# A change to a kernel

A Trainium2 kernel in raw Bass. Each change is traced through the code before it is run; then its result is given, and at the end why.

## The inputs

From the reference program:

~~~python
kernel_name = 'mk_gnn_preln_d2_gnn_r8_4cfd62'
~~~

The reference program's inputs, by name, type and shape:

~~~text
x: float32 [6250, 128]
src: int32 [200000]
dst: int32 [200000]
edge_attr_64: float32 [200000, 64]
edge_weight: float32 [200000]
L0_gnn_We1: float32 [64, 128]
L0_gnn_be1: float32 [128]
L0_gnn_We2: float32 [128, 128]
L0_gnn_be2: float32 [128]
L0_gnn_Wt: float32 [1, 128]
L0_gnn_bt: float32 [128]
L0_gnn_Wn1: float32 [256, 128]
L0_gnn_bn1: float32 [128]
L0_gnn_Wn2: float32 [128, 128]
L0_gnn_bn2: float32 [128]
L1_gnn_W1: float32 [128, 128]
L1_gnn_b1: float32 [128]
L1_gnn_W2: float32 [128, 128]
L1_gnn_b2: float32 [128]
~~~

## The kernel

This version passes the check below. Parts that the changes do not touch are left out, as marked.

~~~python
from contextlib import ExitStack
import concourse.bass as bass
from concourse import mybir
F32 = mybir.dt.float32
F32R = mybir.dt.float32r
BF16 = mybir.dt.bfloat16
F16 = mybir.dt.float16
I32 = mybir.dt.int32
ALU = mybir.AluOpType
ACT = mybir.ActivationFunctionType
AX = mybir.AxisListType
P = 128
D = 128
K_EDGE = 64
N_NODES = 6250
N_EDGES = 200000
EPS = 1e-5
NT = -(-N_NODES // P)
GT = 7
NG = NT // GT
N_PAD = NT * P
assert NG * GT == NT
TB = 4
BLK = TB * P
RING = 4
NPAIR = -(-N_EDGES // (2 * BLK * RING)) * RING
NBODY = NPAIR // RING
NB = 2 * NPAIR
NTILE = NB * TB
E_PAD = NTILE * P
W_LOG2 = 6
W = 1 << W_LOG2
ACC = N_PAD + W
NBP = 98
NBJ = NB // NBP
assert NBP * NBJ == NB
MAX_SWEEPS = N_PAD // W + 1
FULL_TILES = N_EDGES // P
TAIL = N_EDGES % P
assert TAIL in (0, 32, 64, 96)
CW = 10
CK = CW * NT
VTS = (8, 8, 6, 6, 6)
VT = max(VTS)
VH = VT // 2
CB = 5
NCB = 26
NWIN = CB * NCB
NH = NWIN // 2
C_NODES = NWIN * CW
assert CB > RING and NCB % 2 == 0 and CK <= 512 and NWIN % 2 == 0 and NH <= P and NCB < NBODY
ROUND = 1.5 * 2.0 ** 23
VISIT = 2048
MAX_VISITS = -(-NTILE // min(VTS))
assert len(VTS) == CB and all(v % 2 == 0 for v in VTS) and NTILE < VISIT and VISIT * (NTILE + 1) < 2 ** 24
NP3 = 3
def gnn_program(nc, x, ea, ew, src, src_tiles, dst_tiles, dst_blocks, We1, be1, We2, be2, Wt, bt, Wn1, bn1, Wn2, bn2,
                W1, b1, W2, b2, out):
    ctx = ExitStack()
    with ctx:
        def sb(name, shape, dt=F32):
            return ctx.enter_context(nc.sbuf_tensor(name, shape, dt))
        def sem(name):
            return ctx.enter_context(nc.semaphore(name))
        def dram(name, shape, dt=F32):
            return nc.dram_tensor(name, shape, dt, kind="Internal").ap()
        table0 = dram("table0", (N_PAD, D))
        table1 = dram("table1", (N_PAD, NP3 * D), BF16)
        base_d = dram("base_d", (NB,), I32)
        great_d = dram("great_d", (NB,), I32)
# ... lines 71 to 97 left out
        EC = E_PAD // P
        CROW = CB * CW
        HOT = VT * (P + CK) // 2
# ... lines 101 to 108 left out
        src_b, key = src_b_all[:, 0:NTILE], key_all[:, 0:NTILE]
        at = 2 * (NTILE + VT)
        src_t, rel_add = (arena[:, at + i * NTILE:at + (i + 1) * NTILE] for i in range(2))
        src_i = rel_add.bitcast(I32)
        c_sums = [arena[:, at + j * NT * CROW:at + (j + 1) * NT * CROW].rearrange("p (a n) -> p a n", a=NT) for j in (0, 1)]
        at += 2 * NT * CROW
        hot_src = arena[:, at:at + VT * P // 2].bitcast(BF16).rearrange("p (t c) -> p t c", t=VT)
        at += VT * P // 2
        hot_key = arena[:, at:at + VT * CK // 2].bitcast(BF16).rearrange("p (t c) -> p t c", t=VT)
        c_rows = sb("c_rows", [CROW, D])
        dst_t = sb("dst_t", [P, NTILE], I32)
# ... lines 120 to 128 left out
        win_low = sb("win_low", [P, 1])
        win_n = sb("win_n", [P, 5])
        win_i = sb("win_i", [P, 2], I32)
        win_row = sb("win_row", [1, NWIN], I32)
        win_off = sb("win_off", [P, NWIN])
        iota_b = sb("iota_b", [P, P], F16)
        iota_k = sb("iota_k", [P, CK], F16)
        zeros = sb("zeros", [1, CK], BF16)
        rel = sb("rel", [P, NTILE])
        idx = sb("idx", [P, RING, 2 * TB], I32)
        RROW = RING * 2 * TB * D
        big = sb("big", [P, RROW * NP3 // 2])
        assert RROW * NP3 // 2 == RROW + 2 * 2 * TB * D
        rows = big[:, 0:RROW].rearrange("p (u q t d) -> p u q t d", u=RING, q=2, t=TB)
        msg = big[:, RROW:RROW + 2 * 2 * TB * D].rearrange("p (m q t d) -> p m q t d", m=2, q=2, t=TB)
        rows1 = big[:, :].bitcast(BF16).rearrange("p (u q t i d) -> p u q t i d", u=RING, q=2, t=TB, i=NP3)
        parts = big[:, 0:2 * GT * D * NP3 // 2].bitcast(BF16).rearrange("p (s t i d) -> p s t i d", s=2, t=GT, i=NP3)
        left = big[:, GT * D * NP3:GT * D * NP3 + GT * D].rearrange("p (t d) -> p t d", t=GT)
        ef = sb("ef", [P, 2, BLK])
        half_at = RROW + 2 * TB * D - GT * D
        stages, stages2 = ([a[:, 0:GT * D].rearrange("p (t d) -> p t d", t=GT) for a in pair] for pair in (
            (big[:, RROW + 2 * TB * D:], big[:, half_at:]),
            (ef[:, :, :].rearrange("p q c -> p (q c)"), big[:, half_at - GT * D:])))
        assert NBJ * BLK + 2 * NB <= half_at - GT * D and GT * D * (NP3 + 1) <= RROW + 2 * TB * D
        dst_b = big[0:NBP, 0:NBJ * BLK].bitcast(I32).rearrange("p (j c) -> p j c", j=NBJ)
        cand_row, span_row = big[0:1, NBJ * BLK:NBJ * BLK + NB], big[0:1, NBJ * BLK + NB:NBJ * BLK + 2 * NB].bitcast(I32)
        nodes_flat = nodes[:, :, :].rearrange("p t d -> p (t d)")
        tleast_all, tgreat_all = (nodes_flat[:, i * NTILE:(i + 1) * NTILE].bitcast(I32) for i in (0, 1))
        meets, firsts = (nodes_flat[:, i * NTILE:(i + 1) * NTILE] for i in (2, 3))
        assert 4 * NTILE <= NT * D and NTILE == EC
        hot = sb("hot", [P, 2, 2, TB, W], F32R)
        hot1 = sb("hot1", [P, 2, TB, W], BF16)
        BANK = 512
        ps = ctx.enter_context(nc.psum_tensor("ps", [P, 8 * BANK], F32))
        p_hid = [ps[:, q * BANK:(q + 1) * BANK] for q in (0, 1)]
        p_iota = ps[:, 2 * BANK:2 * BANK + W]
        p_ef = [ps[:, q * BANK:(q + 1) * BANK] for q in (3, 4)]
        p_pre = [ps[:, q * BANK:(q + 1) * BANK] for q in (5, 6)]
        p_agg = ps[:, 7 * BANK:7 * BANK + 4 * W].rearrange("p (q s w) -> p q s w", q=2, s=2)
        p_iota1 = ps[:, 7 * BANK + 4 * W:7 * BANK + 5 * W]
        p_c = [ps[:, q * BANK:q * BANK + CK] for q in (0, 1)]
        p_cs = ps[0:CROW, 2 * BANK:2 * BANK + D]
        p_cst = ps[:, 3 * BANK:3 * BANK + CROW]
        p_turn, p_prod = ([ps[:, q * BANK:q * BANK + GT * D].rearrange("p (t d) -> p t d", t=GT) for q in pair]
                          for pair in ((0, 4), (2, 6)))
        ident = sb("ident", [P, P])
        x_loaded = [sem(f"x_loaded{g}") for g in range(NG)]
        params_loaded = sem("params_loaded")
        dst_loaded = sem("dst_loaded")
        dst_tiles_loaded = sem("dst_tiles_loaded")
        consts_made = sem("consts_made")
        base_made = sem("base_made")
        base_stored = sem("base_stored")
        base_loaded = sem("base_loaded")
        sweeps_made = sem("sweeps_made")
        dve_chain = sem("dve_chain")
        var_made = sem("var_made")
        root_made = sem("root_made")
        stats_made = sem("stats_made")
        normed = sem("normed")
        turned = sem("turned")
        stage2_made = sem("stage2_made")
        prod_made = sem("prod_made")
        nodes_made = sem("nodes_made")
        xh_made = sem("xh_made")
        table0_stored = sem("table0_stored")
        table1_stored = [sem(f"table1_stored{s}") for s in (0, 1)]
        ea_loaded = [sem(f"ea_loaded{u}") for u in range(RING)]
        ew_loaded = [sem(f"ew_loaded{u}") for u in range(RING)]
        idx_loaded = [sem(f"idx_loaded{u}") for u in range(RING)]
        gathered = [[sem(f"gathered{u}{q}") for q in (0, 1)] for u in range(RING)]
        hid_mm = sem("hid_mm")
        ef_mm = sem("ef_mm")
        pre_mm = sem("pre_mm")
        pairs_begun = sem("pairs_begun")
        agg_mm = sem("agg_mm")
        tw_made = sem("tw_made")
        hid_made = sem("hid_made")
        ef_made = sem("ef_made")
        pre_made = sem("pre_made")
        msg_made = sem("msg_made")
        acc_added = sem("acc_added")
        hot_made = sem("hot_made")
        rel_made = sem("rel_made")
        rel1_made = sem("rel1_made")
        windows_moved = sem("windows_moved")
        x1_stats = sem("x1_stats")
        out_chain = sem("out_chain")
        acc_staged = sem("acc_staged")
        counts_moved = sem("counts_moved")
        x1_chain = sem("x1_chain")
        acc_zeroed = sem("acc_zeroed")
        upd_mm = sem("upd_mm")
        x1_made = sem("x1_made")
        normed1 = sem("normed1")
        staged1 = sem("staged1")
        turned1 = sem("turned1")
        acc1_made = sem("acc1_made")
        idx1_loaded = [sem(f"idx1_loaded{u}") for u in range(RING)]
        gathered1 = [[sem(f"gathered1{u}{q}") for q in (0, 1)] for u in range(RING)]
        slot1_free = sem("slot1_free")
        hot1_made = sem("hot1_made")
        acc1_added = sem("acc1_added")
        tile_ends_loaded = sem("tile_ends_loaded")
        tile_up_made = sem("tile_up_made")
        win_made = sem("win_made")
        win_stored = sem("win_stored")
        win_loaded = sem("win_loaded")
        src_loaded = sem("src_loaded")
        c_hot = sem("c_hot")
        c_hot_free = sem("c_hot_free")
        turns_begun = sem("turns_begun")
        c_built = sem("c_built")
        c_moved = sem("c_moved")
        c_done = sem("c_done")
        c_staged = sem("c_staged")
        c_turned = sem("c_turned")
        parts_first = sem("parts_first")
        parts_chain = sem("parts_chain")
        parts_made = sem("parts_made")
        c_added = sem("c_added")
        hid2_mm = sem("hid2_mm")
        hid2_made = sem("hid2_made")
        out_mm = sem("out_mm")
        out_made = sem("out_made")
        out_stored = sem("out_stored")
        N_PARAMS = 16
        block = ctx.enter_context(nc.Block())
        def load_params(engine):
            return (engine.value_load(params[0:1, 0:1], min_val=1, max_val=MAX_SWEEPS),
                    engine.value_load(params[0:1, 1:2], min_val=0, max_val=NBODY - NCB - 1),
                    engine.value_load(params[0:1, 2:3], min_val=NCB + 1, max_val=MAX_SWEEPS * NBODY),
                    engine.value_load(params[0:1, 3:4], min_val=NCB + 1, max_val=NBODY))
        def body_at(start, b):
            return nc.s_assert_within(start + b, 0, NBODY - 1,
                                      skip_runtime_bounds_check_because="b ends at NBODY - start")
        def group(ap, g):
            return ap[:, bass.ds(g * GT, GT)]
        def acc_group(g, which=0):
            v = acc[:, which, 0:N_PAD].rearrange("f (p t) -> f t p", t=NT)
            return v[:, bass.ds(g * GT, GT), :]
        @block.sync
        def _(sp):
            sp.dma_start(dst_b, dst_blocks).then_inc(dst_loaded, 16)
            for g in range(NG):
                sp.dma_start(xs[:, g * GT:(g + 1) * GT, :],
                             x[:, g * GT * D:(g + 1) * GT * D].rearrange("p (t d) -> p t d", d=D))\
                  .then_inc(x_loaded[g], 16)
                if g == 0:
                    sp.dma_start(dst_t[:, :], dst_tiles).then_inc(dst_tiles_loaded, 16)
            for to, of in ((wn1a, Wn1[0:D, :]), (wn1b, Wn1[D:2 * D, :]), (we2, We2), (wn2, Wn2), (w1, W1), (w2, W2)):
                sp.dma_start(to[:, :], of).then_inc(params_loaded, 16)
            for q in (0, 1):
                sp.dma_start(we1[q * K_EDGE:(q + 1) * K_EDGE, :], We1).then_inc(params_loaded, 16)
            with nc.allow_non_contiguous_dma(reason="five columns"):
                for i, b in enumerate((be1, be2, bt, b1, Wt.rearrange("a p -> (a p)"))):
                    sp.dma_start(cols[:, i:i + 1], b.rearrange("(p a) -> p a", a=1)).then_inc(params_loaded, 16)
            for to, b in ((bn1_r, bn1), (bn2_r, bn2), (b2_r, b2)):
                sp.dma_start(to[:, :], b.rearrange("(a d) -> a d", a=1).to_broadcast([P, D])).then_inc(params_loaded, 16)
            sp.wait_ge(base_made, 2)
            sp.dma_start(base_d.rearrange("(p j) -> p j", j=NBJ), least[:, :]).then_inc(base_stored, 16)
            sp.dma_start(great_d.rearrange("(p j) -> p j", j=NBJ), great[:, :]).then_inc(base_stored, 16)
            sp.dma_start(tleast_d.rearrange("(p j) -> p j", p=NBP), tleast[:, :, :].rearrange("p j t -> p (j t)"))\
              .then_inc(base_stored, 16)
            sp.dma_start(tgreat_d.rearrange("(p j) -> p j", p=NBP), tgreat[:, :, :].rearrange("p j t -> p (j t)"))\
              .then_inc(base_stored, 16)
            sp.wait_ge(base_stored, 64)
            one_row = base_d.rearrange("(a n) -> a n", a=1)
            great_one = great_d.rearrange("(a n) -> a n", a=1)
            sp.dma_start(great_all[:, :], great_one.to_broadcast([P, NB])).then_inc(base_loaded, 16)
            sp.dma_start(base_all[:, :], one_row.to_broadcast([P, NB])).then_inc(base_loaded, 16)
            sp.wait_ge(sweeps_made, 1)
            sweeps, start, total, bodies = load_params(sp)
            t0 = table0.rearrange("(p t) d -> p t d", t=NT)
            with sp.Fori(0, NG) as g:
                sp.wait_ge(nodes_made, g + 1)
                sp.dma_start(t0[:, bass.ds(g * GT, GT), :], nodes[:, bass.ds(g * GT, GT), :]).then_inc(table0_stored, 16)
            sp.wait_ge(table0_stored, 16 * NG)
            for to, of in ((tleast_all, tleast_d), (tgreat_all, tgreat_d)):
                sp.dma_start(to[0:NH, :], of.rearrange("(a n) -> a n", a=1).to_broadcast([NH, NTILE]))\
                  .then_inc(tile_ends_loaded, 16)
            ew_v = ew.rearrange("p c -> (p c)").rearrange("(n c) -> n c", c=2 * BLK)
            def load_pair(at, b, u, first):
                pair = at * RING + u
                if not first:
                    for q in (0, 1):
                        sp.wait_ge(gathered[u][q], b * (16 * TB))
                sp.dma_start(idx[:, u, :], src[bass.ds(pair, 1), :, :].rearrange("a p t -> p (a t)"))\
                  .then_inc(idx_loaded[u], 16)
                if not first:
                    sp.wait_ge(hid_mm, b * (2 * RING) + (2 * u + 2 - 2 * RING))
                sp.dma_start(ea_s[:, u, :], ea[bass.ds(pair, 1), :, :].rearrange("a p c -> p (a c)"))\
                  .then_inc(ea_loaded[u], 16)
                if not first:
                    sp.wait_ge(ef_made, b * (2 * RING) + (2 * u + 2 - 2 * RING))
                sp.dma_start(tw[:, u, :, :].rearrange("p q c -> p (q c)"), ew_v[bass.ds(pair, 1), :].to_broadcast([P, 2 * BLK]))\
                  .then_inc(ew_loaded[u], 16)
            for u in range(RING):
                load_pair(0, 0, u, True)
            with sp.Fori(1, NBODY) as b:
                for u in range(RING):
                    load_pair(b, b, u, False)
            with sp.If(sweeps > 1):
                with sp.Fori(1, sweeps) as s:
                    with sp.Fori(0, NBODY) as b:
                        for u in range(RING):
                            load_pair(b, s * NBODY + b, u, False)
            sp.wait_ge(win_made, 2)
            for h in (0, 1):
                sp.dma_start(win_d[h * NH:(h + 1) * NH].rearrange("(p a) -> p a", a=1), win_i[0:NH, h:h + 1])\
                  .then_inc(win_stored, 16)
            sp.wait_ge(win_stored, 32)
            sp.dma_start(win_row[:, :], win_d.rearrange("(a n) -> a n", a=1)).then_inc(win_loaded, 16)
            sp.wait_ge(acc_added, sweeps * NB)
            sp.dma_start(count_n[:, :], acc[0:1, 1, 0:N_PAD].rearrange("a (p t) -> a p t", t=NT)).then_inc(counts_moved, 16)
            sp.dma_start(src_i, src_tiles).then_inc(src_loaded, 16)
            t1 = table1.rearrange("(p t) d -> p t d", t=NT)
            for g in range(NG):
                sp.wait_ge(parts_made, g + 1)
                sp.dma_start(t1[:, g * GT:(g + 1) * GT, :], parts[:, g % 2].rearrange("p t i d -> p t (i d)"))\
                  .then_inc(table1_stored[g % 2], 16)
            body = sp.alloc_register("body")
            sp.reg_mov(body, 0)
            with sp.Fori(0, sweeps) as s:
                with sp.Fori(0, bodies) as b:
                    done = sp.snap(body, min_val=0, max_val=MAX_SWEEPS * NBODY)
                    for u in range(RING):
                        pair = body_at(start, b) * RING + u
                        sp.wait_ge(slot1_free, done * RING + u + 1)
                        sp.dma_start(idx[:, u, :], src[bass.ds(pair, 1), :, :].rearrange("a p t -> p (a t)"))\
                          .then_inc(idx1_loaded[u], 16)
                    sp.reg_add(body, body, 1)
            ov = out.rearrange("p (t d) -> p t d", d=D)
            with sp.Fori(0, NG) as g:
                sp.wait_ge(out_made, g + 1)
                sp.dma_start(ov[:, bass.ds(g * GT, GT), :], xs[:, bass.ds(g * GT, GT), :]).then_inc(out_stored, 16)
            sp.wait_ge(out_stored, 16 * NG)
        @block.gpsimd
        def _(pool):
            pool.memset(ident[:, :], 0.0).then_inc(consts_made, 1)
            pool.memset(ones[:, :].bitcast(F32), 1.0).then_inc(consts_made, 1)
            pool.iota(iota_s[:, :], pattern=[[1, W]], base=0, channel_multiplier=0,
                      allow_small_or_imprecise_dtypes=True).then_inc(consts_made, 1)
            for to, pattern, base, step in ((iota_b, [[1, P]], 0, 0), (iota_k, [[1, CK]], 0, 0),
                                            (blk_up, [[1, NB]], 1, 0),
                                            (win_low, [[0, 1]], 0, CW), (win_off, [[CK, NWIN]], 0, 0)):
                pool.iota(to[:, :], pattern=pattern, base=base, channel_multiplier=step,
                          allow_small_or_imprecise_dtypes=True).then_inc(consts_made, 1)
            pool.memset(zeros[:, :], 0.0).then_inc(consts_made, 1)
            pool.wait_ge(consts_made, 9)
            pool.affine_select(out=ident[:, :], in_=ident[:, :], compare_op=ALU.not_equal, fill=1.0,
                               base=0, pattern=[[-1, P]], channel_multiplier=1).then_inc(consts_made, 1)
            pool.iota(tile_up, pattern=[[1, NTILE]], base=1, channel_multiplier=0,
                      allow_small_or_imprecise_dtypes=True).then_inc(tile_up_made, 1)
            pool.memset(acc[:, :, :], 0.0).then_inc(acc_zeroed, 1)
            pool.wait_ge(sweeps_made, 1)
            sweeps, start, total, bodies = load_params(pool)
            def gather_pair(table, to, u, landed):
                for q in (0, 1):
                    for t in range(TB):
                        at = q * TB + t
                        pool.indirect_dma_start(
                            to(u, q, t), None, table,
                            bass.IndirectOffsetOnAxis(ap=idx[:, u, at:at + 1], axis=0))\
                            .then_inc(landed[u][q], 16)
            def to_rows(u, q, t):
                return rows[:, u, q, t, :]
            def to_rows1(u, q, t):
                return rows1[:, u, q, t].rearrange("p i d -> p (i d)")
            pool.wait_ge(table0_stored, 16 * NG)
            for u in range(RING):
                pool.wait_ge(idx_loaded[u], 16)
                gather_pair(table0, to_rows, u, gathered)
            with pool.Fori(1, sweeps * NBODY) as b:
                for u in range(RING):
                    pool.wait_ge(pre_made, b * (2 * RING) + (2 * u + 2 - 2 * RING))
                    pool.wait_ge(idx_loaded[u], b * 16 + 16)
                    pool.sem_inc(pairs_begun, 1)
                    gather_pair(table0, to_rows, u, gathered)
            for g in range(NG):
                pool.wait_ge(normed1, g + 1)
                if g >= 2:
                    pool.wait_ge(turned1, g - 1)
                pool.tensor_copy((stages2[0], stages[0])[g % 2], nodes[:, g * GT:(g + 1) * GT, :]).then_inc(staged1, 1)
            for s in (0, 1):
                pool.wait_ge(table1_stored[s], 16 * ((NG + 1 - s) // 2))
            with pool.Fori(0, total) as b:
                for u in range(RING):
                    pool.wait_ge(slot1_free, b * RING + u + 1)
                    pool.wait_ge(idx1_loaded[u], b * 16 + 16)
                    pool.sem_inc(pairs_begun, 1)
                    gather_pair(table1, to_rows1, u, gathered1)
        @block.scalar
        def _(act):
            def root(which):
                act.wait_ge(var_made, which)
                act.activation(var[:, :], var[:, :], ACT.Sqrt).then_inc(root_made, 1)
            root(1)
            act.wait_ge(stats_made, 1)
            for g in range(NG):
                if g >= 2:
                    act.wait_ge(turned, g - 1)
                    act.wait_ge(xh_made, g - 1)
                for t in range(g * GT, (g + 1) * GT):
                    i = act.activation(stages[g % 2][:, t - g * GT, :], xs[:, t, :], ACT.Relu,
                                       bias=shift[:, t:t + 1], scale=rstd[:, t:t + 1])
                i.then_inc(normed, 1)
            act.wait_ge(sweeps_made, 1)
            sweeps, start, total, bodies = load_params(act)
            def hidden(q, n, first):
                act.wait_ge(hid_mm, n + (q + 1))
                if not first:
                    act.wait_ge(ef_mm, n + (q - 1))
                act.activation(hid[:, q, :], p_hid[q], ACT.Relu, bias=be1_c).then_inc(hid_made, 1)
            def weight(q, b, u):
                act.wait_ge(ew_loaded[u], b * 16 + 16)
                act.activation(tw[:, u, q, :], tw[:, u, q, :], ACT.Sigmoid, bias=bt_c, scale=wt_c).then_inc(tw_made, 1)
            def message(q, n, m):
                act.wait_ge(pre_made, n + (q + 1))
                v = msg[:, m, q, :, :].rearrange("p t d -> p (t d)")
                act.activation(v, v, ACT.Relu).then_inc(msg_made, 1)
            def pair_step(b, u, first):
                n = b * (2 * RING) + 2 * u
                for q in (0, 1):
                    hidden(q, n, first)
                for q in (0, 1):
                    weight(q, b, u)
                if not first:
                    for q in (0, 1):
                        message(q, n - 2, (u + 1) % 2)
            act.wait_ge(params_loaded, 16 * N_PARAMS)
            with act.Fori(0, sweeps) as s:
                for u in range(RING):
                    pair_step(s * NBODY, u, u == 0)
                with act.Fori(1, NBODY) as b:
                    for u in range(RING):
                        pair_step(s * NBODY + b, u, False)
                for q in (0, 1):
                    message(q, s * NB + (NB - 2), 1)
            act.wait_ge(acc_added, sweeps * NB)
            for g in range(NG):
                if g >= 2:
                    act.wait_ge(upd_mm, g - 1)
                act.activation(stages[g % 2], acc_group(g), ACT.Copy).then_inc(acc_staged, 1)
            root(2)
            act.wait_ge(stats_made, 2)
            for g in range(NG):
                for u in range(GT):
                    t = g * GT + u
                    i = act.activation(nodes[:, t, :],
                                       xs[:, t, :], ACT.Relu,
                                       bias=shift[:, t:t + 1], scale=rstd[:, t:t + 1])
                i.then_inc(normed1, 1)
                act.wait_ge(normed1, g + 1)
                if g >= 2:
                    act.wait_ge(table1_stored[g % 2], 16 * (g // 2))
                act.activation(parts[:, g % 2, :, 0, :], nodes[:, g * GT:(g + 1) * GT, :], ACT.Copy).then_inc(parts_first, 1)
            def move_windows(k, half, windows):
                for i in windows:
                    act.wait_ge(c_built, k * CB + i + 1)
                    act.activation(c_sums[half].rearrange("p a (i n) -> p i n a", i=CB)[:, i, :, :],
                                   p_c[(half * CB + i) % 2].rearrange("p (n a) -> p n a", a=NT), ACT.Copy).then_inc(c_moved, 1)
            def move_rows(batches):
                act.wait_ge(c_done, batches + 1)
                act.activation(c_rows[:, :], p_cs, ACT.Copy).then_inc(c_staged, 1)
# ... lines 494 to 512 left out
        def _(pe):
# ... lines 514 to 534 left out
            def hidden_products(b, u, n, first):
                pe.wait_ge(ea_loaded[u], b * 16 + 16)
                if not first:
                    pe.wait_ge(hid_made, n)
                for q in (0, 1):
                    k = slice(q * K_EDGE, (q + 1) * K_EDGE)
                    pe.matmul(p_hid[q], we1[k, :], ea_s[k, u, :], start=True, stop=True).then_inc(hid_mm, 1)
            def edge_products(n, first):
                for q in (0, 1):
                    pe.wait_ge(hid_made, n + (q + 1))
                    if not first:
                        pe.wait_ge(ef_made, n + (q - 1))
                    pe.matmul(p_ef[q], we2[:, :], hid[:, q, :], start=True, stop=True).then_inc(ef_mm, 1)
            def message_products(n, first):
                for q in (0, 1):
                    pe.wait_ge(ef_made, n + (q + 1))
                    if not first:
                        pe.wait_ge(pre_made, n + (q - 1))
                    for t in range(TB):
                        i = pe.matmul(p_pre[q][:, t * D:(t + 1) * D], ef[:, q, t * P:(t + 1) * P], wn1b[:, :],
                                      start=True, stop=True)
                    i.then_inc(pre_mm, 1)
# ... lines 557 to 569 left out
            def pair_step(b, u, since):
                n = b * (2 * RING) + 2 * u
                hidden_products(b, u, n, since == 0)
                if since >= 1:
                    message_products(n - 2, since == 1)
                if since >= 2:
                    aggregate(n - 4, u % 2, since == 2)
                edge_products(n, since == 0)
            pe.wait_ge(nodes_made, NG)
            with pe.Fori(0, sweeps) as s:
                for u in range(RING):
                    pair_step(s * NBODY, u, u)
                with pe.Fori(1, NBODY) as b:
                    for u in range(RING):
                        pair_step(s * NBODY + b, u, RING)
                message_products(s * NB + (NB - 2), False)
                aggregate(s * NB + (NB - 4), 0, False)
# ... lines 587 to 601 left out
            pe.wait_ge(acc1_made, NG)
            pe.sem_inc(slot1_free, RING)
            pe.sem_inc(c_done, 1)
            pe.sem_inc(c_staged, 1)
            def sum_rows(b, u):
                n = b * (2 * RING) + 2 * u
                pe.wait_ge(hot1_made, n + 2)
                for q in (0, 1):
                    pe.wait_ge(gathered1[u][q], b * (16 * TB) + 16 * TB)
                    for t in range(TB):
                        for p in range(NP3):
                            i = pe.matmul(p_agg[:, q, 0, :], rows1[:, u, q, t, p, :], hot1[:, q, t, :],
                                          start=(t == 0 and p == 0), stop=(t == TB - 1 and p == NP3 - 1))
                i.then_inc(slot1_free, 1)
# ... lines 616 to 635 left out
            def row_sums(batches, half, i):
                if i == 0:
                    pe.wait_ge(c_moved, batches * CB + 2)
                    pe.wait_ge(c_staged, batches)
                for a in range(cuts[i], cuts[i + 1]):
                    m = pe.matmul(p_cs, c_sums[half][:, a, :], nodes[:, a, :], start=(a == 0), stop=(a == NT - 1))
                if i == CB - 2:
                    m.then_inc(c_done, 1)
            def turn_rows(batches):
                pe.wait_ge(c_staged, batches + 1)
                pe.wait_ge(c_added, batches)
                pe.sem_inc(turns_begun, 1)
                pe.transpose(p_cst, c_rows[:, :], ident[0:CROW, 0:CROW]).then_inc(c_turned, 1)
            pe.wait_ge(win_loaded, 16)
            pe.wait_ge(normed1, NG)
            def batch(k, half, first):
                for i in range(CB):
                    if i < RING:
                        sum_rows(k, i)
                    if i == CB - 1 and not first:
                        turn_rows(k)
                    count_window(k, half, i)
                    if i < CB - 1 and not first:
                        row_sums(k, 1 - half, i)
# ... lines 660 to 688 left out
        def _(dve):
            step = [0]
            def chain(instruction):
                step[0] += 1
                return instruction.then_inc(dve_chain, 1)
            def settle():
                dve.wait_ge(dve_chain, step[0])
# ... lines 696 to 737 left out
            settle()
            chain(dve.tensor_scalar(cand_row, cand_row, 1.0, None, ALU.subtract))
            chain(dve.tensor_scalar(params[:, 0:1], params[:, 0:1], W_LOG2, None, ALU.logical_shift_right))
            settle()
            chain(dve.tensor_reduce(params[:, 1:2], cand_row, AX.X, ALU.min))
            chain(dve.tensor_scalar(params[:, 0:1], params[:, 0:1], 1, None, ALU.add))
            settle()
            chain(dve.tensor_scalar(params[:, 1:2], params[:, 1:2], 3, None, ALU.logical_shift_right))
            settle()
            chain(dve.tensor_scalar(params[:, 1:2], params[:, 1:2], NBODY - NCB - 1, None, ALU.min))
            settle()
            chain(dve.tensor_scalar(params[:, 3:4], params[:, 1:2], -1, NBODY, ALU.mult, ALU.add))
            settle()
            dve.tensor_tensor(params[:, 2:3], params[:, 3:4], params[:, 0:1], ALU.mult).then_inc(sweeps_made, 1)
            dve.wait_ge(params_loaded, 16 * N_PARAMS)
            bn1_g = bn1_r[:, :].rearrange("p (a d) -> p a d", a=1).to_broadcast([P, GT, D])
            for g in range(NG + 1):
                if g < NG:
                    x_g = xs[:, g * GT:(g + 1) * GT, :]
                    dve.wait_ge(normed, g + 1)
                    dve.tensor_tensor(x_g, x_g, stages[g % 2], ALU.add).then_inc(xh_made, 1)
                    dve.wait_ge(turned, g + 1)
                    if g >= 2:
                        dve.wait_ge(prod_made, g - 1)
                    dve.tensor_copy(stages2[g % 2], p_turn[g % 2]).then_inc(stage2_made, 1)
                m = g - 1
                if m >= 0:
                    dve.wait_ge(prod_made, m + 1)
                    dve.tensor_tensor(nodes[:, m * GT:(m + 1) * GT, :], p_prod[m % 2], bn1_g, ALU.add)\
                       .then_inc(nodes_made, 1)
            dve.wait_ge(sweeps_made, 1)
            sweeps, start, total, bodies = load_params(dve)
            dve.wait_ge(nodes_made, NG)
            chain(dve.tensor_copy(p_iota, iota_s[:, :]))
            def first_windows():
                chain(dve.tensor_copy(base_now[:, :], base_all[0:1, :]))
                chain(dve.tensor_tensor(rel[:, :].rearrange("p (n t) -> p n t", t=TB),
                                        dst_t[:, :].rearrange("p (n t) -> p n t", t=TB),
                                        base_all[:, :].rearrange("p (n a) -> p n a", a=1).to_broadcast([P, NB, TB]),
                                        ALU.subtract))
                settle()
                chain(dve.memset(rel[:, FULL_TILES + (TAIL > 0):NTILE], -float(2 * N_PAD)))
                if TAIL:
                    chain(dve.memset(rel[TAIL:P, FULL_TILES:FULL_TILES + 1], -float(2 * N_PAD)))
                settle()
            def next_windows(done, n):
                dve.tensor_scalar(rel[:, :], rel[:, :], float(W), None, ALU.subtract).then_inc(done, 1)
                dve.tensor_scalar(base_now[:, :], base_now[:, :], W, N_PAD, ALU.add, ALU.min).then_inc(done, 1)
                dve.wait_ge(done, n * 2 + 2)
                dve.sem_inc(windows_moved, 1)
            iota_t, iota1_t = (p.rearrange("p (a w) -> p a w", a=1).to_broadcast([P, TB, W]) for p in (p_iota, p_iota1))
            def one_hot(to, iota, b, u, q):
                at = b * (RING * 2 * TB) + (2 * u + q) * TB
                r = rel[:, bass.ds(at, TB)].rearrange("p (t a) -> p t a", a=1).to_broadcast([P, TB, W])
                return dve.tensor_tensor(to[:, q, :, :], iota, r, ALU.is_equal)
            dve.wait_ge(dst_tiles_loaded, 16)
            first_windows()
            dve.wait_ge(acc_zeroed, 1)
            chain(dve.memset(p_agg, 0.0))
            def window_base(blk):
                return dve.value_load(base_now[0:1, bass.ds(blk, 1)], min_val=0, max_val=N_PAD)
            def add_sums(total, blk, pairs):
                starts = [window_base(blk + q) for q in (0, 1)]
                dve.wait_ge(agg_mm, pairs)
                for q, at in enumerate(starts):
                    to = acc[:, :, bass.ds(at, W)]
                    dve.wait_ge(acc_added, total + q)
                    dve.tensor_tensor(to, p_agg[:, q, :, :], to, ALU.add).then_inc(acc_added, 1)
            def messages(n, s, b, u):
                for q in (0, 1):
                    dve.wait_ge(pre_mm, n + (q + 1))
                    dve.wait_ge(gathered[u][q], (s * NBODY + b) * (16 * TB) + 16 * TB)
                    dve.tensor_tensor(msg[:, u % 2, q, :, :].rearrange("p t d -> p (t d)"), p_pre[q],
                                      rows[:, u, q, :, :].rearrange("p t d -> p (t d)"), ALU.add)\
                       .then_inc(pre_made, 1)
                for q in (0, 1):
                    one_hot(hot[:, u % 2], iota_t, b, u, q).then_inc(hot_made, 1)
            def weigh(n, u):
                for q in (0, 1):
                    dve.wait_ge(ef_mm, n + (q + 1))
                    dve.wait_ge(tw_made, n + (q + 1))
                    dve.scalar_tensor_tensor(out=ef[:, q, :], in0=p_ef[q], scalar=be2_c, in1=tw[:, u, q, :],
                                             op0=ALU.add, op1=ALU.mult).then_inc(ef_made, 1)
            def pair_step(s, b, u, since):
                blk = b * (2 * RING) + 2 * u
                n = s * NB + blk
                if since >= 1:
                    messages(n - 2, s, b if u else b - 1, (u - 1) % RING)
                if since >= 2:
                    add_sums(n - 4, blk - 4, s * NPAIR + b * RING + (u - 1))
                weigh(n, u)
            def window_entries(h):
                w = slice(0, NH)
                low, high, first, last, n = (win_n[w, i:i + 1] for i in range(5))
                chain(dve.tensor_scalar(low, win_low[w, :], float(h * NH * CW), None, ALU.add))
                chain(dve.tensor_scalar(high, win_low[w, :], float(h * NH * CW + CW - 1), None, ALU.add))
                settle()
                chain(dve.tensor_scalar(meets[w, :], tleast_all[w, :], high, None, ALU.is_le))
                settle()
                chain(dve.scalar_tensor_tensor(out=meets[w, :], in0=tgreat_all[w, :], scalar=low, in1=meets[w, :],
                                               op0=ALU.is_ge, op1=ALU.mult))
                settle()
                chain(dve.scalar_tensor_tensor(out=firsts[w, :], in0=tile_up[w, :], scalar=-float(NTILE + 1), in1=meets[w, :],
                                               op0=ALU.add, op1=ALU.mult))
                settle()
                chain(dve.tensor_reduce(first, firsts[w, :], AX.X, ALU.min))
                chain(dve.tensor_tensor(meets[w, :], meets[w, :], tile_up[w, :], ALU.mult))
                settle()
                chain(dve.tensor_reduce(last, meets[w, :], AX.X, ALU.max))
                chain(dve.tensor_scalar(first, first, float(NTILE), None, ALU.add))
                settle()
                chain(dve.tensor_scalar(first, first, float(NTILE - 1), None, ALU.min))
                settle()
                chain(dve.tensor_tensor(n, last, first, ALU.subtract))
                settle()
                chain(dve.tensor_scalar(n, n, 1.0, float(VISIT), ALU.max, ALU.mult))
                settle()
                dve.tensor_tensor(win_i[w, h:h + 1], n, first, ALU.add).then_inc(win_made, 1)
            def sweep(s, entries):
                for u in range(RING):
                    pair_step(s, 0, u, u)
                    if entries and u % 2:
                        window_entries(u // 2)
                with dve.Fori(1, NBODY) as b:
                    for u in range(RING):
                        pair_step(s, b, u, RING)
                messages(s * NB + (NB - 2), s, NBODY - 1, RING - 1)
                add_sums(s * NB + (NB - 4), NB - 4, s * NPAIR + (NPAIR - 1))
                add_sums(s * NB + (NB - 2), NB - 2, s * NPAIR + NPAIR)
                dve.wait_ge(acc_added, s * NB + NB)
                next_windows(rel_made, s)
            dve.wait_ge(tile_ends_loaded, 32)
            dve.wait_ge(tile_up_made, 1)
            sweep(0, True)
            with dve.If(sweeps > 1):
                with dve.Fori(1, sweeps) as s:
                    sweep(s, False)
            dve.wait_ge(counts_moved, 16)
            def add_bias(g):
                for t in range(g * GT, (g + 1) * GT):
                    i = dve.scalar_tensor_tensor(out=xs[:, t, :], in0=bn2_r[:, :], scalar=count_n[:, t:t + 1],
                                                 in1=xs[:, t, :], op0=ALU.mult, op1=ALU.add)
                i.then_inc(x1_chain, 1)
# ... lines 881 to 911 left out
            def add_sums1(batches, total, blk, pairs):
                starts = [window_base(blk + q) for q in (0, 1)]
                dve.wait_ge(c_added, batches)
                dve.wait_ge(slot1_free, pairs + RING)
                for q, at in enumerate(starts):
                    to = acc[:, 0, bass.ds(at, W)]
                    dve.wait_ge(acc1_added, total + q)
                    dve.tensor_tensor(to, p_agg[:, q, 0, :], to, ALU.add).then_inc(acc1_added, 1)
            def pair_hots(b, u):
                for q in (0, 1):
                    one_hot(hot1, iota1_t, b, u, q).then_inc(hot1_made, 1)
            def pair_sums(n, b, u, batches):
                add_sums1(batches, n * (2 * RING) + 2 * u, b * (2 * RING) + 2 * u, n * RING + u + 1)
# ... lines 925 to 948 left out
            def window_hots(k, i):
# ... lines 950 to 954 left out
                with dve.Fori(0, visits) as v:
                    at = nc.s_assert_within(first + v * VTS[i], 0, NTILE - 1,
                                            skip_runtime_bounds_check_because="the last visit begins at a tile")
                    made = dve.snap(seen, min_val=0, max_val=NWIN * MAX_VISITS * 2)
                    n = VTS[i] // 2
                    for h in (0, 1):
                        dve.wait_ge(c_hot_free, made + (h + 1))
                        half_src = src_b_all[:, h * n:NTILE + VT][:, bass.ds(at, n)].rearrange("p (t a) -> p t a", a=1)
                        dve.tensor_tensor(hot_src[:, h * VH:h * VH + n, :], iota_v.to_broadcast([P, n, P]),
                                          half_src.to_broadcast([P, n, P]), ALU.is_equal)
                        for t in range(n):
                            m = dve.tensor_scalar(hot_key[:, h * VH + t, :], iota_k[:, :], win_off[:, bass.ds(win, 1)],
                                                  key_all[:, h * n + t:NTILE + VT][:, bass.ds(at, 1)],
                                                  ALU.add, ALU.is_equal)
                        m.then_inc(c_hot, 1)
                    dve.reg_add(seen, seen, 2)
            dve.wait_ge(win_loaded, 16)
            dve.sem_inc(c_hot_free, 2)
            dve.sem_inc(c_moved, 2)
            dve.sem_inc(c_added, 1)
            acc_c = acc[:, 0, 0:C_NODES].rearrange("p (i k n) -> p k i n", k=NCB, n=CW)
            def add_rows(batches):
                dve.wait_ge(c_turned, batches)
                to = acc_c[:, bass.ds(batches - 1, 1), :, :].rearrange("p a i n -> p (a i) n")
                dve.tensor_tensor(to, p_cst.rearrange("p (i n) -> p i n", i=CB), to, ALU.add).then_inc(c_added, 1)
            def batch(k, first):
                at = body_at(start, k)
                for i in range(CB):
                    if i < RING:
                        pair_hots(at, i)
                    window_hots(k, i)
                    if i < RING:
                        pair_sums(k, at, i, 1 if first else k)
                if not first:
                    dve.wait_ge(acc1_added, k * (2 * RING) + 2 * RING)
                    add_rows(k)
# ... lines 991 to 999 left out
            with dve.If(sweeps > 1):
                body = dve.alloc_register("body")
                dve.reg_mov(body, bodies)
                with dve.Fori(1, sweeps) as s:
                    done = dve.snap(body, min_val=0, max_val=MAX_SWEEPS * NBODY)
                    dve.wait_ge(acc1_added, done * (2 * RING))
                    next_windows(rel1_made, s - 1)
                    with dve.Fori(0, bodies) as b:
                        done = dve.snap(body, min_val=0, max_val=MAX_SWEEPS * NBODY)
                        for u in range(RING):
                            pair_hots(body_at(start, b), u)
# ... lines 1011 to 1020 left out
def kernel(x, src, dst, edge_attr_64, edge_weight, **w):
# ... lines 1022 to 1045 left out
    args = {k: nc.dram_tensor(f"in_{k}", a.shape, mybir.dt.from_np(a.dtype), kind="ExternalInput").ap()
            for k, a in arrays.items()}
    out = nc.dram_tensor("out", (P, NT * D), F32, kind="ExternalOutput").ap()
# ... lines 1049 to 1052 left out
~~~

## The check

Each version is built for the chip and then run in the instruction-level simulator with its race detector on. The run must end, and the outputs must be finite and agree with the reference within bounds. A version can fail by a data race, a semaphore race, a deadlock, NaN or inf, wrong values, a read of memory that it has not written, or a refusal by the build. The simulator fills memory that was never written with NaN and refuses most reads of bytes that still belong to an earlier tile. The race detector takes semaphore waits and drains, with what follows from them, as order. Queue order serves between TensorE's matmuls and transposes, except in the row-tile case below; on another engine it does not order a compute instruction's write after an earlier compute instruction's read, whatever the distance. It also counts as data races, when nothing orders them, two engines on one PSUM bank and 32-partition quadrant, reads included; two matmuls from different row tiles of one tiling mode into one bank and quadrant; and two Pool instructions in which different Q7 cores both read or both write the same 16 partitions, the cores being counted from each operand's start partition. A wait on an engine's compute instruction covers its earlier compute instructions. Most reads of SBUF or PSUM bytes last written under another tensor's name are refused, padding included.

## Change 1, to the kernel above

~~~diff
--- before.py
+++ after.py
@@ -197,6 +197,9 @@
         ew_loaded = [sem(f"ew_loaded{u}") for u in range(RING)]
         idx_loaded = [sem(f"idx_loaded{u}") for u in range(RING)]
         gathered = [[sem(f"gathered{u}{q}") for q in (0, 1)] for u in range(RING)]
+        seventh_gathered = [sem(f"seventh_gathered{u}") for u in range(RING)]
+        eighth_gathered = [sem(f"eighth_gathered{u}") for u in range(RING)]
+        assert 2 * TB == 8
         hid_mm = sem("hid_mm")
         ef_mm = sem("ef_mm")
         pre_mm = sem("pre_mm")
@@ -311,8 +314,7 @@
             def load_pair(at, b, u, first):
                 pair = at * RING + u
                 if not first:
-                    for q in (0, 1):
-                        sp.wait_ge(gathered[u][q], b * (16 * TB))
+                    sp.wait_ge(pairs_begun, b * RING + (u - 1))
                 sp.dma_start(idx[:, u, :], src[bass.ds(pair, 1), :, :].rearrange("a p t -> p (a t)"))\
                   .then_inc(idx_loaded[u], 16)
                 if not first:
@@ -390,7 +392,10 @@
                         pool.indirect_dma_start(
                             to(u, q, t), None, table,
                             bass.IndirectOffsetOnAxis(ap=idx[:, u, at:at + 1], axis=0))\
-                            .then_inc(landed[u][q], 16)
+                            .then_inc(landed[at], 16)
+            landed0 = [[gathered[u][0]] * 4 + [gathered[u][1]] * 2 + [seventh_gathered[u], eighth_gathered[u]]
+                       for u in range(RING)]
+            landed1 = [[gathered1[u][q] for q in (0, 1) for t in range(TB)] for u in range(RING)]
             def to_rows(u, q, t):
                 return rows[:, u, q, t, :]
             def to_rows1(u, q, t):
@@ -398,13 +403,21 @@
             pool.wait_ge(table0_stored, 16 * NG)
             for u in range(RING):
                 pool.wait_ge(idx_loaded[u], 16)
-                gather_pair(table0, to_rows, u, gathered)
+                if u >= 1:
+                    pool.wait_ge(seventh_gathered[u - 1], 16)
+                if u >= 2:
+                    pool.wait_ge(eighth_gathered[u - 2], 16)
+                pool.sem_inc(pairs_begun, 1)
+                gather_pair(table0, to_rows, u, landed0[u])
             with pool.Fori(1, sweeps * NBODY) as b:
                 for u in range(RING):
                     pool.wait_ge(pre_made, b * (2 * RING) + (2 * u + 2 - 2 * RING))
                     pool.wait_ge(idx_loaded[u], b * 16 + 16)
+                    last = (u - 1) % RING
+                    pool.wait_ge(seventh_gathered[last], (b if u == 0 else b + 1) * 16)
+                    pool.wait_ge(eighth_gathered[(u - 2) % RING], (b if u < 2 else b + 1) * 16)
                     pool.sem_inc(pairs_begun, 1)
-                    gather_pair(table0, to_rows, u, gathered)
+                    gather_pair(table0, to_rows, u, landed0[u])
             for g in range(NG):
                 pool.wait_ge(normed1, g + 1)
                 if g >= 2:
@@ -417,7 +430,7 @@
                     pool.wait_ge(slot1_free, b * RING + u + 1)
                     pool.wait_ge(idx1_loaded[u], b * 16 + 16)
                     pool.sem_inc(pairs_begun, 1)
-                    gather_pair(table1, to_rows1, u, gathered1)
+                    gather_pair(table1, to_rows1, u, landed1[u])
         @block.scalar
         def _(act):
             def root(which):
@@ -806,7 +819,12 @@
             def messages(n, s, b, u):
                 for q in (0, 1):
                     dve.wait_ge(pre_mm, n + (q + 1))
-                    dve.wait_ge(gathered[u][q], (s * NBODY + b) * (16 * TB) + 16 * TB)
+                    if q == 0:
+                        dve.wait_ge(gathered[u][0], (s * NBODY + b) * 64 + 64)
+                    else:
+                        dve.wait_ge(gathered[u][1], (s * NBODY + b) * 32 + 32)
+                        dve.wait_ge(seventh_gathered[u], (s * NBODY + b) * 16 + 16)
+                        dve.wait_ge(eighth_gathered[u], (s * NBODY + b) * 16 + 16)
                     dve.tensor_tensor(msg[:, u % 2, q, :, :].rearrange("p t d -> p (t d)"), p_pre[q],
                                       rows[:, u, q, :, :].rearrange("p t d -> p (t d)"), ALU.add)\
                        .then_inc(pre_made, 1)
~~~

### Trace

1. The diff, hunk by hunk.
 - Semaphores: adds `seventh_gathered[u]` and `eighth_gathered[u]` (4 + 4) and asserts `2 * TB == 8`.
 - SP `load_pair`: the two waits on `gathered[u][q]` become `sp.wait_ge(pairs_begun, b * RING + (u - 1))`, ahead of the DMA into `idx[:, u, :]`.
 - Pool `gather_pair`: increments `landed[at]`. `landed0` and `landed1` are lists of 8 semaphores per slot.
 - Pool prologue: waits on seventh and eighth, plus `pool.sem_inc(pairs_begun, 1)`.
 - Pool loop: waits on the seventh of the previous pair and the eighth of the pair before that.
 - Pool layer 1: passes `landed1[u]`.
 - DVE `messages`: waits for 64, 32, 16 and 16 per pass instead of 64 and 64.

2. Semaphore declarations. Eight names are added to a printed list of roughly 130, against the 256 on the core in the Trainium skill's overview, of which some are reserved. The assert holds, since TB = 4. No memory grows.

3. The gather lists. `landed0[u]` is four times `gathered[u][0]`, twice `gathered[u][1]`, then seventh and eighth. The loops give `at = q * TB + t`, so q = 0 fills 0..3 and q = 1 fills 4..7. Per pass of a slot, `gathered[u][0]` gains 64, `gathered[u][1]` gains 32, and the others gain 16 each. `landed1[u]` has q outer and t inner, so four of each. PE's `gathered1[u][q]` wait of `b * (16 * TB) + 16 * TB` still matches.

4. DVE's waits, with i = s * NBODY + b. At i = 0 they are 64, 32, 16, 16; at i = 1 they are 128, 64, 32, 32. NPAIR = 49 * 4 = 196 and NBODY = 49, so the last pass of sweep 0 (i = 48) waits 3136, 1568, 784, 784. These equal the totals after 49 passes. `rows[:, u, 1]` is read only after gathers 4 to 7, all four of them. Can the increments of pass i + 1 help meet the wait of pass i? Pool issues them after `pre_made` covers the pair four back, and that increment comes after DVE's waits. Each wait therefore needs every increment of its own pass.

5. Pool's counts. In the prologue, pair 0 waits on nothing new. Pair 1 waits for seventh[0] >= 16, pair 2 for seventh[1] and eighth[0], and pair 3 for seventh[2] and eighth[1]. In the loop at b = 1, u = 0: seventh[3] >= 16 and eighth[2] >= 16, which are pairs 3 and 2. At u = 1: seventh[0] >= 32 (pair 4) and eighth[3] >= 16 (pair 3). At u = 2: seventh[1] >= 32 (pair 5) and eighth[0] >= 32 (pair 4). At u = 3: seventh[2] >= 32 (pair 6) and eighth[1] >= 32 (pair 5). At b = 48, u = 0: seventh[3] >= 768, which is 48 passes. Each slot's semaphore has only one DMA in flight when it is awaited, as Pool itself issues the next one later. No semaphore race arises there.

6. `pairs_begun`. With global pair p = b * RING + u, the value after p begins is p + 1, because the prologue now increments too. SP's wait before loading p is p - 1, so pair p - 2 has begun. For p = 4 the wait is 3 and pair 2 has begun, which means eighth[0] of pair 0 and seventh[1] of pair 1 are complete. For p = 7 the wait is 6: pair 5 has begun, with eighth of pair 3 and seventh of pair 4. In a later sweep b is `s * NBODY + b`, matching Pool's flat count. Only Pool increments the semaphore, in program order, and the layer 1 increments come after all these waits. No reset is printed.

7. Is there a cycle? SP at p waits on Pool at p - 2. Pool at p - 2 needs idx p - 2 (already issued by SP), its own earlier gathers, and `pre_made` of pair p - 6. DVE makes that in pair step p - 5, which needs `ea` and `ew` loads up to p - 5 and gathers of p - 6. PE's `message_products` for p - 6 sits in step p - 5 behind `hidden_products`, whose inputs are loaded. SP's `hid_mm` and `ef_made` waits at p - 1 name pair p - 5; ACT needs `ew` p - 5. `aggregate` is partly left out and is not touched. Every arrow points to an earlier pair, so no cycle is seen. The final pair, p = 195 in sweep 0, needs 194, which Pool reaches on pair 193.

8. The risky access: SP writes all eight columns of `idx[:, u, :]` for p while gathers of p - 4 read them. Are all eight gathers of p - 4 finished? The old waits named all eight. The new chain names eighth of p - 4 and sevenths through p - 3. `pre_made` at Pool's pair p - 2 reaches only p - 6, so gathers 1 to 6 of p - 4 are not awaited by name. Issue order alone would not do: the DMA page warns that two DMAs on one queue are not ordered.

9. Test of that against what completion means. The Trainium skill's DMA page states that a semaphore increment is a strongly ordered write landing only after every earlier write from that SDMA engine, across its queues, and that SWDGE posts the +1 from all 16 engines whatever the shape. These gathers are Pool DMAs, hence SWDGE. A full 16 on `eighth_gathered[u]` means that each of the 16 engines has landed its earlier writes, gathers 1 to 6 of that pair included. A gather whose rows have landed has used its indices. The k < 16 trap on the same page, where a sequencer posts the missing counts at once, is a HWDGE case and does not apply.

10. Does the check grant that order? It covers earlier compute instructions by a wait on a later compute instruction of the same engine, and it accepts what follows from semaphore waits. Pool's `pairs_begun` increment also stands behind the issue of all gathers of p - 4. If the detector kept each gather's index read as a separate DMA event with no queue coverage, this would be a data race on `idx`. The printed text does not settle that fully, and it remains the one open weakness.

11. Other users of `idx` and `rows`. Pool overwrites `rows[:, u]` for p after `pre_made` of p - 4, unchanged. Layer 1 loads into `idx` follow `acc_added >= sweeps * NB` on SP, behind DVE's waits on all four semaphores of every pair, so they hold. `parts` aliases the same `big` bytes and is written by ACT after the same `acc_added` wait. The layer 1 loop gains no wait beyond its existing ones.

12. Builder side. Register expressions such as `b * RING + (u - 1)` with a negative constant at u = 0 have the shape of the existing `2 * u + 2 - 2 * RING`. At b = 1, u = 0 the value is 3, so it is never negative. No operand or access pattern changes.

13. Weighing. Counts agree at first, middle and last trips, and no cycle or semaphore race appears. The riskiest new access is SP's DMA into `idx[:, u, :]`, closed by `pool.wait_ge(eighth_gathered[(u - 2) % RING], ...)` followed by `pool.sem_inc(pairs_begun, 1)`. That closure holds if the eighth gather's completion covers the six before it. The forecast is a pass, with a data race on `idx` as the main alternative.

Verdict before the run: it passes the check (chance of passing: 60 in 100).

### Result

The version passed the check.

## Why change 1 passed

A near version failed with a semaphore race:

~~~text
SemaphoreRace: Pool (I-622) waits for semaphore $147 gathered31 >= 48, which can be met by Pool (I-592) (incremented it to 16), Pool (I-595) (incremented it to 32), Pool (I-598) (incremented it to 48) and also by Pool (I-595) (incremented it to 32), Pool (I-598) (incremented it to 48), Pool (I-601) (incremented it to 64): on hardware the wait may pass after either.
~~~

From that version to this one (the hunks that bear on the fault; one other is left out):

~~~diff
--- before.py
+++ after.py
@@ -198,4 +198,7 @@
         idx_loaded = [sem(f"idx_loaded{u}") for u in range(RING)]
         gathered = [[sem(f"gathered{u}{q}") for q in (0, 1)] for u in range(RING)]
+        seventh_gathered = [sem(f"seventh_gathered{u}") for u in range(RING)]
+        eighth_gathered = [sem(f"eighth_gathered{u}") for u in range(RING)]
+        assert 2 * TB == 8
         hid_mm = sem("hid_mm")
         ef_mm = sem("ef_mm")
@@ -312,6 +315,5 @@
                 pair = at * RING + u
                 if not first:
-                    for q in (0, 1):
-                        sp.wait_ge(gathered[u][q], b * (16 * TB))
+                    sp.wait_ge(pairs_begun, b * RING + (u - 1))
                 sp.dma_start(idx[:, u, :], src[bass.ds(pair, 1), :, :].rearrange("a p t -> p (a t)"))\
                   .then_inc(idx_loaded[u], 16)
@@ -391,5 +393,8 @@
                             to(u, q, t), None, table,
                             bass.IndirectOffsetOnAxis(ap=idx[:, u, at:at + 1], axis=0))\
-                            .then_inc(landed[u][q], 16)
+                            .then_inc(landed[at], 16)
+            landed0 = [[gathered[u][0]] * 4 + [gathered[u][1]] * 2 + [seventh_gathered[u], eighth_gathered[u]]
+                       for u in range(RING)]
+            landed1 = [[gathered1[u][q] for q in (0, 1) for t in range(TB)] for u in range(RING)]
             def to_rows(u, q, t):
                 return rows[:, u, q, t, :]
@@ -399,5 +404,10 @@
             for u in range(RING):
                 pool.wait_ge(idx_loaded[u], 16)
-                gather_pair(table0, to_rows, u, gathered)
+                if u >= 1:
+                    pool.wait_ge(seventh_gathered[u - 1], 16)
+                if u >= 2:
+                    pool.wait_ge(eighth_gathered[u - 2], 16)
+                pool.sem_inc(pairs_begun, 1)
+                gather_pair(table0, to_rows, u, landed0[u])
             with pool.Fori(1, sweeps * NBODY) as b:
                 for u in range(RING):
@@ -405,7 +415,8 @@
                     pool.wait_ge(idx_loaded[u], b * 16 + 16)
                     last = (u - 1) % RING
-                    pool.wait_ge(gathered[last][1], (b if u == 0 else b + 1) * (16 * TB) - 16)
+                    pool.wait_ge(seventh_gathered[last], (b if u == 0 else b + 1) * 16)
+                    pool.wait_ge(eighth_gathered[(u - 2) % RING], (b if u < 2 else b + 1) * 16)
                     pool.sem_inc(pairs_begun, 1)
-                    gather_pair(table0, to_rows, u, gathered)
+                    gather_pair(table0, to_rows, u, landed0[u])
             for g in range(NG):
                 pool.wait_ge(normed1, g + 1)
@@ -809,5 +820,10 @@
                 for q in (0, 1):
                     dve.wait_ge(pre_mm, n + (q + 1))
-                    dve.wait_ge(gathered[u][q], (s * NBODY + b) * (16 * TB) + 16 * TB)
+                    if q == 0:
+                        dve.wait_ge(gathered[u][0], (s * NBODY + b) * 64 + 64)
+                    else:
+                        dve.wait_ge(gathered[u][1], (s * NBODY + b) * 32 + 32)
+                        dve.wait_ge(seventh_gathered[u], (s * NBODY + b) * 16 + 16)
+                        dve.wait_ge(eighth_gathered[u], (s * NBODY + b) * 16 + 16)
                     dve.tensor_tensor(msg[:, u % 2, q, :, :].rearrange("p t d -> p (t d)"), p_pre[q],
                                       rows[:, u, q, :, :].rearrange("p t d -> p (t d)"), ALU.add)\
~~~

The place most easily broken is Pool's throttle, which lets a pair begin while the previous pair's last gather may still be in flight. The near version expressed that on a shared semaphore: `pool.wait_ge(gathered[last][1], (b if u == 0 else b + 1) * (16 * TB) - 16)`. For `gathered31` at b = 1, u = 0 this is 48, and four gathers each add 16. The message says 48 can be met by I-592, I-595 and I-598, or by I-595, I-598 and I-601, so the wait does not show which three gathers landed.

This version gives the seventh and eighth gathers their own semaphores. `pool.wait_ge(seventh_gathered[last], (b if u == 0 else b + 1) * 16)` needs every increment issued on it so far, since Pool issues the slot's next one only later. DVE's four waits likewise need full totals: 64, 32, 16 and 16 per pass.

The reload of `idx[:, u, :]` is held by `sp.wait_ge(pairs_begun, b * RING + (u - 1))`. For pair p it means that pair p - 2 has begun, which stands behind `eighth_gathered` of p - 4. The eighth gather's completion covers the index reads of the pair's first six; on the chip, by the DMA page's strongly ordered increment with all 16 engines posting.

The trace in hindsight. The forecast was right. Step 5 decided the counts, with steps 6, 8 and 9 deciding the `idx` reload.

Step 7 stands on a recount: SP's `hid_mm` wait at pair p - 1 is b * 8 + 2u + 2 - 8 with that pair's b and u, which names pair p - 5, as it says. Step 11 stands too: `messages` runs for every pair before the last `acc_added`.

Step 2's "roughly 130" is too high: the printed declarations make 113 semaphores, and 121 with the eight new ones, still under the 256 on the core, of which some are reserved.

The pass settles step 10's doubt: the checker accepts the eighth gather's completion as covering the index reads of gathers 1 to 6. Step 7 rested partly on the left-out `aggregate`.

To carry over. When a wait asks for part of what several in-flight DMAs add to one semaphore, check whether another subset can reach the value. Give the awaited DMA its own semaphore, and recount every consumer's total.
